# A change to a kernel

A Trainium2 kernel in raw Bass. Each change is traced through the code before it is run; then its result is given, and at the end why.

## The inputs

From the reference program:

~~~python
kernel_name = 'mk_decoder_postln_d1_seqx_r8_c1c582'
~~~

The reference program's inputs, by name, type and shape:

~~~text
x: float32 [16, 128, 128]
ctx_768: float32 [16, 128, 96]
L0_attn_Wq: float32 [128, 128]
L0_attn_Wk: float32 [128, 128]
L0_attn_Wv: float32 [128, 128]
L0_attn_Wo: float32 [128, 128]
L0_xattn_Wv: float32 [64, 128]
L0_xattn_bv: float32 [64]
L0_xattn_Wt: float32 [64, 96]
L0_xattn_bt: float32 [64]
L0_ffn_gate_w: float32 [128, 8]
L0_ffn_w1: float32 [8, 128, 512]
L0_ffn_b1: float32 [8, 512]
L0_ffn_w2: float32 [8, 512, 128]
L0_ffn_b2: float32 [8, 128]
~~~

## The kernel

This version passes the check below. Parts that the changes do not touch are left out, as marked.

~~~python
from contextlib import ExitStack
import concourse.bass as bass
from concourse import mybir
F32 = mybir.dt.float32
F16 = mybir.dt.float16
BF16 = mybir.dt.bfloat16
I32 = mybir.dt.int32
U32 = mybir.dt.uint32
ALU = mybir.AluOpType
ACT = mybir.ActivationFunctionType
AX_X = mybir.AxisListType.X
P = 128
HEADS, HD = 16, 8
EXPERTS, TOP = 8, 2
LN_EPS = 1e-5
NORM_EPS = 1e-6
COS_CAP = 1e8
TINY = 1e-30
W1_SCALE = 16.0
def decoder_layer(nc, x, xT, ctxT, w_qkvT, w_oT, w_xvT, b_v, w_tT, b_t, gate_w, w1, b1T, w2, b2, out):
    T = x.shape[0]
    TILES = T // P
    PAIRS = TILES // 2
    CD, XH = ctxT.shape[0], w_tT.shape[1]
    FF = w1.shape[2]
    FC = FF // P
    ET = 2 * P
    SLOTS = TOP * T // ET + EXPERTS - 1
    RING = 4
    assert RING % 2 == 0 and PAIRS % 2 == 0
    CAP = T + ET
    DUMMIES = EXPERTS - 1
    PADS = (EXPERTS + DUMMIES) * ET // P
    RETURN, WEIGHT = P, P + 1
    ROW = P + 2
    SCAN = HEADS * HD * HD
    x_rows = nc.dram_tensor("x_rows", (EXPERTS * CAP + DUMMIES * ET, ROW), F32, kind="Internal").ap()
    y_rows = nc.dram_tensor("y_rows", (TOP * T + PADS * P, P), F32, kind="Internal").ap()
    with ExitStack() as ctx:
        def sb(name, shape, dt=F32):
            return ctx.enter_context(nc.sbuf_tensor(name, shape, dt))
        def sem(name):
            return ctx.enter_context(nc.semaphore(name))
        wqkv = sb("wqkv", [P, 3 * P])
# ... lines 45 to 60 left out
        before = sb("before", [P, P], BF16)
        ones = sb("ones", [P, P])
        ones16 = sb("ones16", [P, P], BF16)
        half = sb("half", [P, TILES])
        iota_e = sb("iota_e", [P, EXPERTS])
# ... lines 66 to 72 left out
        padding = sb("padding", [P, PADS, ROW])
# ... lines 74 to 125 left out
        rwsum = sb("rwsum", [P, 2])
        chosen = sb("chosen", [P, 2, TOP])
        onehot = sb("onehot", [P, 2 * TOP, EXPERTS])
        member = [sb(f"member{p}", [P, 2, EXPERTS], BF16) for p in range(2)]
        macc = [sb(f"macc{p}", [P, EXPERTS], BF16) for p in range(2)]
        msum = sb("msum", [P, EXPERTS], BF16)
        place = sb("place", [P, 2, EXPERTS])
        placed = sb("placed", [P, 2 * TOP, EXPERTS])
        rowf = sb("rowf", [P, 2 * TOP])
        rowi = [sb(f"rowi{p}", [P, 2 * TOP], I32) for p in range(2)]
        pay = [sb(f"pay{p}", [P, 2, TOP, ROW]) for p in range(2)]
        cnt_i = sb("cnt_i", [P, EXPERTS], I32)
        cup_i = sb("cup_i", [P, EXPERTS], I32)
        nt_i = sb("nt_i", [P, EXPERTS], I32)
        nt = sb("nt", [P, EXPERTS])
        ntc = sb("ntc", [P, EXPERTS])
        past = sb("past", [P, SLOTS, EXPERTS])
        pnt = sb("pnt", [P, SLOTS, EXPERTS])
        ej = sb("ej", [P, SLOTS])
        first_j = sb("first_j", [P, SLOTS])
        off_j = sb("off_j", [P, SLOTS])
        off_rows = sb("off_rows", [P, SLOTS])
        row_j = sb("row_j", [P, SLOTS])
        row_i = sb("row_i", [P, SLOTS], I32)
        e_i = sb("e_i", [P, SLOTS], I32)
        def cut_up(buffer, width):
            flat = buffer[:, :, :].rearrange("p t c -> p (t c)")
            return [flat[:, r * 2 * width:(r + 1) * 2 * width].rearrange("p (t c) -> p t c", t=2) for r in range(RING)]
        xrow = cut_up(kv, ROW)
        y_sb = cut_up(prod, P)
        ridx = [sb(f"ridx{r}", [P, 2], I32) for r in range(RING)]
        wrow = [sb(f"wrow{r}", [P, 2]) for r in range(RING)]
        ysum = sb("ysum", [P, 2, P])
        xeT = [sb(f"xeT{r}", [P, 2 * ET], F16) for r in range(2)]
        g_sb = [sb(f"g_sb{r}", [P, FC * ET]) for r in range(2)]
        y_in = sb("y_in", [P, TOP, TILES, P])
        z1 = w1_raw[:, 0:TILES * P].rearrange("p (t d) -> p t d", d=P)
# ... lines 163 to 169 left out
        ps = ctx.enter_context(nc.psum_tensor("ps", [P, 8, 512], F32))
        bank = [ps[:, b, :] for b in range(8)]
        QKV = ps[:, 0:2, :]
        CUM = [bank[2], bank[3]]
        TR, MM, DOT, GATE = bank[4], bank[5], bank[6], bank[7]
        HB = [[bank[2 * h + f // 2][:, f % 2 * ET:(f % 2 + 1) * ET] for f in range(FC)] for h in range(2)]
        XB = [bank[4], bank[5]]
        YB = [bank[6], bank[7]]
        ld_wqkv, ld_w, ld_ctx, ld_big, ld_w1 = sem("ld_wqkv"), sem("ld_w"), sem("ld_ctx"), sem("ld_big"), sem("ld_w1")
        ld_x = [sem(f"ld_x{p}") for p in range(2)]
        ld_xT = [sem(f"ld_xT{p}") for p in range(2)]
        consts, vconsts = sem("consts"), sem("vconsts")
        tproj, tread, tnorm, tn2_ok, itn_ok, itnT_ps, itnT_ok, itnrow_ps, itnrow_ok = (
            sem(n) for n in ("tproj", "tread", "tnorm", "tn2_ok", "itn_ok", "itnT_ps", "itnT_ok", "itnrow_ps", "itnrow_ok"))
        w1s_ok, w1hi_ok, w1lo_ok = sem("w1s_ok"), sem("w1hi_ok"), sem("w1lo_ok")
        qkv_ps, qkv_read, phi_ok, kv_ok, kcum_ps, kcum_read, qn_ok, cum_ps, prod_ok = (
            sem(n) for n in ("qkv_ps", "qkv_read", "phi_ok", "kv_ok", "kcum_ps", "kcum_read", "qn_ok", "cum_ps", "prod_ok"))
        oT_ps, oT_ok, y_ps, y_read, mv1_ok, ve1_ok, rstd1_ok, nmr1_ok, x1_ok, x1T_ps, x1T_ok, vT_ps, vT_ok = (
            sem(n) for n in ("oT_ps", "oT_ok", "y_ps", "y_read", "mv1_ok", "ve1_ok", "rstd1_ok", "nmr1_ok", "x1_ok", "x1T_ps",
                             "x1T_ok", "vT_ps", "vT_ok"))
        dot_ps, vn2_ok, ivn_ok, dot_read, mv2_ok, ve2_ok, rstd2_ok, nmr2_ok, x2_ok, x2T_ps, x2T_ok = (
            sem(n) for n in ("dot_ps", "vn2_ok", "ivn_ok", "dot_read", "mv2_ok", "ve2_ok", "rstd2_ok", "nmr2_ok", "x2_ok",
                             "x2T_ps", "x2T_ok"))
        gate_ps, gdif_ok, gexp_ok, member_ok, macc_ok, pos_ps, pos_read, row_ok, hi_ok, low_ok = (
            sem(n) for n in ("gate_ps", "gdif_ok", "gexp_ok", "member_ok", "macc_ok", "pos_ps", "pos_read", "row_ok", "hi_ok",
                             "low_ok"))
        apart, w_ok, msum_ok = sem("apart"), sem("w_ok"), sem("msum_ok")
        sent, returns_ok = sem("sent"), sem("returns_ok")
        kept = [sem(f"kept{p}") for p in range(2)]
        scattered = [sem(f"scattered{p}") for p in range(2)]
        norm_in, st1_in, wcos_ok, r2_ok, st2_in, gate_in, row_in = (
            sem(n) for n in ("norm_in", "st1_in", "wcos_ok", "r2_ok", "st2_in", "gate_in", "row_in"))
        cnt_ps, table_ok, tsteps, filled = sem("cnt_ps"), sem("table_ok"), sem("tsteps"), sem("filled")
        ld_row = [sem(f"ld_row{r}") for r in range(RING)]
        xe_ps, xe_ok, ridx_ok, wrow_ok, h_ps, g_ok, y2_ps, y2_ok, yw_ok = (
            sem(n) for n in ("xe_ps", "xe_ok", "ridx_ok", "wrow_ok", "h_ps", "g_ok", "y2_ps", "y2_ok", "yw_ok"))
        returned = [sem(f"returned{r}") for r in range(RING)]
        GROUPS = [(0, 3), (3, 7), (7, 11), (11, 14), (14, TILES)]
        ld_y = [sem(f"ld_y{q}") for q in range(len(GROUPS))]
        POOL_GROUPS = (2, 3)
        kv_pool = sem("kv_pool")
        z1_ok, z1_pool, z_ok = sem("z1_ok"), sem("z1_pool"), sem("z_ok")
        zsteps, mv3_ok, ve3_ok, rstd3_ok, nmr3_ok, o_ok, stored = (
            sem(n) for n in ("zsteps", "mv3_ok", "ve3_ok", "rstd3_ok", "nmr3_ok", "o_ok", "stored"))
        CONSTS = 16
        VCONSTS = 5
        W_LOADS, CTX_LOADS, BIG_LOADS = 4, 3, 3
# ... lines 217 to 219 left out
        y_dram = y_rows[0:TOP * T, :].rearrange("(k t p) d -> p k t d", k=TOP, p=P)
        def pipeline(eng, step):
            for n in range(3):
                step(n, n % 2, n // 2, True, True, n >= 1, n >= 2, False)
            with eng.Fori(1, (PAIRS - 2) // 2) as i:
                step(2 * i + 1, 1, i, True, True, True, True, True)
                step(2 * i + 2, 0, i + 1, True, True, True, True, True)
            for n in range(PAIRS - 1, PAIRS + 3):
                step(n, n % 2, n // 2, n + 1 < PAIRS, n < PAIRS, n <= PAIRS, n <= PAIRS + 1, True)
        def at(n, k):
            return isinstance(n, int) and n == k
        def expert_tiles(eng, step, behind=0):
            for j in range(RING):
                step(j, 0, j)
            with eng.Fori(1, SLOTS // RING) as i:
                for r in range(RING):
                    step(RING * i + r, i, r)
            for j in range(SLOTS // RING * RING, SLOTS + behind):
                step(j, j // RING, j % RING)
        def near(j, i, r, d):
            return j + d, i + (r + d) // RING, (r + d) % RING
        def there(j):
            return not isinstance(j, int) or 0 <= j < SLOTS
        def wait_apart(eng, *pairs):
            for s, value in pairs:
                at_least(eng, s, value)
            eng.sem_inc(apart, 1)
        def at_least(eng, s, value):
            if not isinstance(value, int) or value > 0:
                eng.wait_ge(s, value)
        def pad_experts(eng, experts):
            for e in experts:
                n_e = eng.value_load(cnt_i[0:1, e:e + 1], min_val=0, max_val=T)
                eng.dma_start(x_rows[bass.ds(n_e + e * CAP, ET), :].rearrange("(t p) c -> p t c", p=P),
                              padding[:, e * ET // P:(e + 1) * ET // P, :]).then_inc(filled, 16)
        def row_of(eng, j):
            return eng.value_load(row_i[0:1, bass.ds(j, 1)], min_val=0, max_val=EXPERTS * CAP + (DUMMIES - 1) * ET)
        def outer_operands(p, t, d0, ds):
            k = phi[p][:, t, P:2 * P].rearrange("p (h d o) -> p d h o", d=HD, o=1)[:, d0:d0 + ds, :, :]
            v = v_sb[:, t, :].rearrange("p (o h e) -> p o h e", o=1, e=HD)
            o = kv[:, t, d0 * P:(d0 + ds) * P].rearrange("p (d h e) -> p d h e", d=ds, e=HD)
            return k.broadcast_to([P, ds, HEADS, HD]), v.broadcast_to([P, ds, HEADS, HD]), o
        def load_results(eng, k):
            for r in range(RING):
                eng.wait_ge(returned[r], 2 * 16 * len(range(r, SLOTS, RING)))
            for q, (t0, t1) in enumerate(GROUPS):
                eng.dma_start(y_in[:, k, t0:t1, :], y_dram[:, k, t0:t1, :]).then_inc(ld_y[q], 16)
        block = ctx.enter_context(nc.Block())
        @block.sync
        def _(sp):
            def load_xT(n, p):
                at_least(sp, qkv_ps, n - 1)
                sp.dma_start(xT_sb[p][:, :], xT_dram[:, n, :]).then_inc(ld_xT[p], 16)
            def load_x(n, p):
                at_least(sp, y_read, n - 1)
                sp.dma_start(x_sb[p][:, :, :], x_dram[:, n, :, :]).then_inc(ld_x[p], 16)
            def keep_x2(m, p):
                sp.wait_ge(x2_ok, 2 * (m + 1))
                sp.dma_start(x2_all[:, bass.ds(2 * m, 2), :], x2[p][:, :, :]).then_inc(kept[p], 16)
            sp.sem_inc(kept[0], 16)
            sp.sem_inc(kept[1], 16)
            load_xT(0, 0)
            load_xT(1, 1)
            load_x(0, 0)
            for dst, src in ((wo, w_oT), (wxv, w_xvT), (bv, b_v), (gw, gate_w)):
                sp.dma_start(dst[:, :], src).then_inc(ld_w, 16)
            sp.dma_start(w1_raw[:, :].rearrange("p (e f) -> p e f", e=EXPERTS),
                         w1.rearrange("e d f -> d e f")).then_inc(ld_w1, 16)
            sp.dma_start(w2_sb[:, :].rearrange("p (a d) -> p a d", d=P),
                         w2.rearrange("e (c p) d -> p (e c) d", p=P)).then_inc(ld_big, 16)
            sp.dma_start(b1_sb[:, :], b1T).then_inc(ld_big, 16)
            sp.dma_start(b2_sb[:, :], b2.rearrange("(a e) d -> a (e d)", a=1).broadcast_to([P, EXPERTS * P])).then_inc(ld_big, 16)
            def step(n, p, h, s0, s1, s2, s3, s4):
                if s0 and not at(n, 0):
                    load_xT(n + 1, 1 - p)
                if s1 and not at(n, 0):
                    load_x(n, p)
                if s3:
                    keep_x2(n - 2, p)
            pipeline(sp, step)
            sp.wait_ge(table_ok, 1)
            pad_experts(sp, range(0, EXPERTS, 2))
            sp.wait_ge(table_ok, 3)
            first_rows = [row_of(sp, j) for j in range(RING)]
            sp.wait_ge(filled, 16 * EXPERTS)
            for p in range(2):
                sp.wait_ge(scattered[p], 16 * (p + 2 * TOP * (PAIRS // 2)))
            def load_row(j, i, r):
                at_least(sp, xe_ps, j - RING + 1)
                at_least(sp, wrow_ok, j - RING + 1)
                row = first_rows[j] if isinstance(j, int) and j < RING else row_of(sp, j)
                sp.dma_start(xrow[r], x_rows[bass.ds(row, ET), :].rearrange("(t p) c -> p t c", p=P)).then_inc(ld_row[r], 16)
            expert_tiles(sp, load_row)
            load_results(sp, 0)
            for q, (t0, t1) in enumerate(GROUPS):
                sp.wait_ge(o_ok, t1)
                sp.dma_start(out_dram[:, t0:t1, :], o_sb[:, t0:t1, :]).then_inc(stored, 16)
            sp.wait_ge(stored, 16 * len(GROUPS))
        @block.gpsimd
        def _(pool):
# ... lines 320 to 331 left out
            pool.memset(pick[:, :, :], 1.0).then_inc(consts, 1)
            pool.memset(padding[:, :, :], 0.0).then_inc(consts, 1)
            pool.wait_ge(consts, 10)
            pool.affine_select(out=pick[:, :, :], in_=pick[:, :, :], compare_op=ALU.is_equal, fill=0.0, base=0,
# ... lines 336 to 339 left out
            pool.iota(iota_ei[:, :], [[1, EXPERTS]], base=0, channel_multiplier=0).then_inc(consts, 1)
            pool.iota(base_ei[:, :], [[CAP, EXPERTS]], base=0, channel_multiplier=0).then_inc(consts, 1)
            pool.iota(iota_ji[:, :], [[1, SLOTS]], base=0, channel_multiplier=0).then_inc(consts, 1)
            def inverse_norms():
                pool.wait_ge(tn2_ok, 1)
                pool.tensor_tensor(itn[:, :], tn2[:, :], half[:, :], ALU.pow).then_inc(itn_ok, 1)
            def rstd1_of(m):
                wait_apart(pool, (mv1_ok, 2 * (m + 1)), (nmr1_ok, m), (x1_ok, 2 * m))
                pool.tensor_scalar(ve1[:, :], mv1[:, :, 1], LN_EPS, None, ALU.add).then_inc(ve1_ok, 1)
                pool.wait_ge(ve1_ok, m + 1)
                pool.tensor_tensor(rstd1[:, :], ve1[:, :], half[:, 0:2], ALU.pow).then_inc(rstd1_ok, 1)
            def ivn_of(m):
                pool.wait_ge(vn2_ok, m + 1)
                pool.tensor_tensor(ivn[:, :], vn2[:, :], half[:, 0:2], ALU.pow).then_inc(ivn_ok, 1)
            def outer_rest(n, p):
                pool.wait_ge(qkv_read, 3 * n + 3)
                pool.wait_ge(phi_ok, n + 1)
                at_least(pool, cum_ps, 4 * n)
                k, v, o = outer_operands(p, 1, HD // 2, HD // 2)
                pool.tensor_tensor(o, k, v, ALU.mult).then_inc(kv_pool, 1)
            def rstd2_of(m, p):
                wait_apart(pool, (mv2_ok, 2 * (m + 1)), (nmr2_ok, m), (x2_ok, 2 * m))
                pool.tensor_scalar(ve2[:, :], mv2[p][:, :, 1], LN_EPS, None, ALU.add).then_inc(ve2_ok, 1)
                pool.wait_ge(ve2_ok, m + 1)
                pool.tensor_tensor(rstd2[:, :], ve2[:, :], half[:, 0:2], ALU.pow).then_inc(rstd2_ok, 1)
            def low_half(m, p):
                pool.wait_ge(hi_ok, 2 * (m + 1))
                rows16 = pay[p][:, :, :, 0:P].bitcast(F16)
                both = x2[p][:, :, :].rearrange("p t (o d) -> p t o d", o=1).broadcast_to([P, 2, TOP, P])
                pool.tensor_tensor(rows16[:, :, :, P:2 * P], both, rows16[:, :, :, 0:P], ALU.subtract).then_inc(low_ok, 1)
            def sent_before(m, p, h):
                pool.wait_ge(scattered[1 - p], 16 * (2 * TOP * (h + p) + 1 - p))
                pool.sem_inc(sent, 1)
            def scatter(m, p, tiles=(0, 1)):
                wait_apart(pool, (row_ok, m + 1), (returns_ok, m + 1), (w_ok, m + 1), (low_ok, m + 1))
                for c in range(TOP * tiles[0], TOP * (tiles[-1] + 1)):
                    pool.indirect_dma_start(x_rows, bass.IndirectOffsetOnAxis(ap=rowi[p][:, c:c + 1], axis=0),
                                            pay[p][:, c // TOP, c % TOP, :], None).then_inc(scattered[p], 16)
            def low_w1(e):
                cols = bass.ds(e * FF, FF)
                pool.wait_ge(w1hi_ok, e + 1)
                pool.tensor_tensor(w1_lo[:, cols], w1_raw[:, cols], w1_hi[:, cols], ALU.subtract).then_inc(w1lo_ok, 1)
            pool.wait_ge(consts, CONSTS)
            pool.dma_start(x_rows[EXPERTS * CAP:, :].rearrange("(r p) c -> p r c", p=P),
                           padding[:, EXPERTS * ET // P:, :]).then_inc(scattered[1], 16)
            pool.sem_inc(sent, 1)
            def step(n, p, h, s0, s1, s2, s3, s4):
                if at(n, PAIRS):
                    low_half(n - 3, 1 - p)
                    rstd1_of(n - 1)
# ... lines 390 to 393 left out
                    return
                if at(n, PAIRS + 1):
                    ivn_of(n - 2)
                    scatter(n - 4, p, [1])
# ... lines 398 to 402 left out
                    return
                if at(n, 1):
                    inverse_norms()
                if s4:
# ... lines 407 to 421 left out
            def give_back(j, i, r):
                wait_apart(pool, (yw_ok, 2 * (j + 1)), (ridx_ok, j + 1))
                for t in range(2):
                    pool.indirect_dma_start(y_rows, bass.IndirectOffsetOnAxis(ap=ridx[r][:, t:t + 1], axis=0),
                                            y_sb[r][:, t, :], None).then_inc(returned[r], 16)
            expert_tiles(pool, give_back)
            def add_choices(q):
                t0, t1 = GROUPS[q]
                pool.wait_ge(ld_y[q], 16 * TOP)
                pool.tensor_tensor(z1[:, t0:t1, :], y_in[:, 0, t0:t1, :], y_in[:, 1, t0:t1, :], ALU.add).then_inc(z1_pool, 1)
# ... lines 432 to 439 left out
        def _(pe):
            def ctx_project():
                pe.wait_ge(ld_ctx, 16 * CTX_LOADS)
                for c in range(T // 512):
                    pe.matmul(bank[4 + c][0:XH, :], wt[:, :], ctx_sb[:, c * 512:(c + 1) * 512],
                              start=True, stop=True).then_inc(tproj, 1)
            def ctx_norms():
                pe.wait_ge(tread, 2 * (T // 512))
                for b in range(TILES):
                    last = pe.matmul(GATE[:, b:b + 1], tsq[:, b * P:(b + 1) * P], ones[0:XH, 0:1], start=True, stop=True)
                last.then_inc(tnorm, 1)
            def ctx_turn():
                pe.wait_ge(itn_ok, 1)
                pe.wait_ge(consts, CONSTS)
                pe.transpose(DOT[0:TILES, 0:P], itn[:, :], ident[:, :]).then_inc(itnT_ps, 1)
            def ctx_row(c):
                pe.wait_ge(itnT_ok, 1)
                at_least(pe, itnrow_ok, c - 1)
                for b in range(4):
                    last = pe.matmul([DOT, GATE][c % 2][:, b * P:(b + 1) * P], pick[:, 4 * c + b, :], itnT[:, :],
                                     start=True, stop=True)
                last.then_inc(itnrow_ps, 1)
            def project(n, p, h):
                if at(n, 0):
                    pe.wait_ge(ld_wqkv, 16)
                pe.wait_ge(ld_xT[p], 16 * (h + 1))
                at_least(pe, qkv_read, 3 * n)
                at_least(pe, kcum_read, n)
                for t in range(2):
                    last = pe.matmul(QKV[:, t, 0:3 * P], xT_sb[p][:, t * P:(t + 1) * P], wqkv[:, :], start=True, stop=True)
                last.then_inc(qkv_ps, 1)
            def cum_k(n, p):
                if at(n, 0):
                    pe.wait_ge(consts, 8)
                pe.wait_ge(phi_ok, n + 1)
                pe.wait_ge(qkv_read, 3 * (n + 1))
                for t in range(2):
                    last = pe.matmul(QKV[:, t, 3 * P:4 * P], upto[:, :], phi[p][:, t, P:2 * P], start=True, stop=True)
                last.then_inc(kcum_ps, 1)
            def cum_kv(n, u):
                pe.wait_ge(kv_ok, 2 * n + u // 2 + 1)
                if u == 3:
                    pe.wait_ge(kv_pool, n + 1)
                at_least(pe, prod_ok, 4 * n + u - 1)
                pe.matmul(CUM[u % 2][:, :], upto[:, :], kv[:, u // 2, (u % 2) * 512:(u % 2 + 1) * 512],
                          start=True, stop=True).then_inc(cum_ps, 1)
            def attend(m, t):
                pe.wait_ge(prod_ok, 4 * m + 2 * t + 2)
                at_least(pe, oT_ok, m)
                for d in range(HD):
                    last = pe.matmul(TR[:, t * P:(t + 1) * P], prod[:, t, d * P:(d + 1) * P], ident[:, :],
                                     start=(d == 0), stop=(d == HD - 1))
                last.then_inc(oT_ps, 1)
            def out_proj(m, early=False):
                pe.wait_ge(oT_ok, m + 1)
                if early:
                    pe.wait_ge(x2T_ok, m - 1)
                else:
                    at_least(pe, vT_ok, 2 * m)
                for t in range(2):
                    last = pe.matmul(MM[:, t * P:(t + 1) * P], oT[:, t * P:(t + 1) * P], wo[:, :], start=True, stop=True)
                last.then_inc(y_ps, 1)
            def turn_x1(m, p):
                pe.wait_ge(x1_ok, 2 * (m + 1))
                at_least(pe, dot_read, m)
                for t in range(2):
                    last = pe.transpose(DOT[:, t * P:(t + 1) * P], x1[p][:, t, :], ident[:, :])
                last.then_inc(x1T_ps, 1)
            def cross_v(m, turned, late=False):
                pe.wait_ge(x1T_ok, m + 1)
                pe.wait_ge(y_read, PAIRS if late else m + 1)
                if turned:
                    at_least(pe, x2T_ok, m)
                pe.matmul(MM[0:XH, 0:2 * P], wxv[:, :], x1T[:, :], start=True, stop=True).then_inc(vT_ps, 1)
            def cross_dots(m):
                pe.wait_ge(vT_ok, 2 * (m + 1))
                for t in range(2):
                    pe.matmul(DOT[:, 2 * P + t:2 * P + t + 1], vsq[:, t * P:(t + 1) * P], ones[0:XH, 0:1], start=True, stop=True)
                    last = pe.matmul(DOT[:, t * P:(t + 1) * P], vT[:, t * P:(t + 1) * P],
                                     tT[:, bass.ds(2 * P * m + t * P, P)], start=True, stop=True)
                last.then_inc(dot_ps, 1)
            def turn_x2(m, p):
                pe.wait_ge(x2_ok, 2 * (m + 1))
                pe.wait_ge(vT_ok, 2 * PAIRS if isinstance(m, int) and m >= PAIRS - 2 else 2 * (m + 1))
                pe.wait_ge(y_read, min(m + 2, PAIRS) if isinstance(m, int) else m + 2)
                for t in range(2):
                    last = pe.transpose(MM[:, t * P:(t + 1) * P], x2[p][:, t, :], ident[:, :])
                last.then_inc(x2T_ps, 1)
            def gate(m):
                pe.wait_ge(x2T_ok, m + 1)
                pe.wait_ge(pos_read, m + 1)
                for t in range(2):
                    last = pe.matmul(GATE[:, t * EXPERTS:(t + 1) * EXPERTS], x2T[:, t * P:(t + 1) * P], gw[:, :],
                                     start=True, stop=True)
                last.then_inc(gate_ps, 1)
            def positions(m, p):
                pe.wait_ge(member_ok, m + 1)
                pe.wait_ge(macc_ok, m + 1)
                for t in range(2):
                    o = GATE[:, (2 + t) * EXPERTS:(3 + t) * EXPERTS]
                    pe.matmul(o, before[:, :], member[p][:, t, :], start=True, stop=False)
                    if t == 1:
                        pe.matmul(o, ones16[:, :], member[p][:, 0, :], start=False, stop=False)
                    last = pe.matmul(o, ones16[:, :], macc[p][:, :], start=False, stop=True)
                last.then_inc(pos_ps, 1)
            def step(n, p, h, s0, s1, s2, s3, s4):
                if at(n, PAIRS):
                    attend(n - 1, 0)
                    turn_x2(n - 3, 1 - p)
                    turn_x1(n - 2, p)
                    attend(n - 1, 1)
                    gate(n - 3)
                    out_proj(n - 1, early=True)
                    cross_v(n - 2, True, late=True)
                    cross_dots(n - 2)
                    positions(n - 3, 1 - p)
                    return
                if at(n, PAIRS + 1):
                    turn_x1(n - 2, p)
                    cross_v(n - 2, False, late=True)
                    cross_dots(n - 2)
                    turn_x2(n - 3, 1 - p)
                    gate(n - 3)
                    positions(n - 3, 1 - p)
                    return
                if at(n, 1):
                    pe.wait_ge(ld_w, 16 * W_LOADS)
                if at(n, 2):
                    pe.wait_ge(itnrow_ok, 4)
                if s1:
# ... lines 570 to 580 left out
                if s4:
                    gate(n - 3)
                if at(n, 1):
                    ctx_turn()
                if s1:
# ... lines 586 to 613 left out
            pe.wait_ge(vconsts, VCONSTS)
            pe.wait_ge(macc_ok, PAIRS + 1)
            pe.wait_ge(pos_read, PAIRS + 1)
            pe.matmul(GATE[:, 0:EXPERTS], ones16[:, :], macc[PAIRS % 2][:, :], start=True, stop=True).then_inc(cnt_ps, 1)
            pe.wait_ge(w1hi_ok, EXPERTS)
            pe.wait_ge(w1lo_ok, EXPERTS)
            pe.wait_ge(ld_big, 16 * BIG_LOADS)
            pe.wait_ge(table_ok, 3)
            def turn_rows(j, i, r):
                pe.wait_ge(ld_row[r], 16 * (i + 1))
                at_least(pe, xe_ok, j - 1)
                for c in range(2):
                    for t in range(2):
                        half_row = xrow[r][:, t, 0:P].bitcast(F16)[:, c * P:(c + 1) * P]
                        last = pe.transpose(XB[r % 2][:, (2 * c + t) * P // 2:(2 * c + t + 1) * P // 2].bitcast(F16),
                                            half_row, ident16[:, :])
                last.then_inc(xe_ps, 1)
            def expert_of(j):
                return pe.value_load(e_i[0:1, bass.ds(j, 1)], min_val=0, max_val=EXPERTS - 1)
# ... lines 633 to 652 left out
            def expert_tile(j, i, r):
                if there(j + 1):
                    turn_rows(*near(j, i, r, 1))
                if there(j):
                    experts[r] = expert_of(j)
                    layer1(j, i, r, experts[r])
                if there(j - 1):
                    layer2(*near(j, i, r, -1), experts[r - 1] if r else expert_of(j - 1))
# ... lines 661 to 663 left out
        def _(act):
# ... lines 665 to 669 left out
            def ctx_out():
                act.wait_ge(ld_ctx, 16 * CTX_LOADS)
                for c in range(T // 512):
                    act.wait_ge(tproj, c + 1)
                    cols = slice(c * 512, (c + 1) * 512)
                    act.activation(tT[:, cols], bank[4 + c][0:XH, :], ACT.Identity, bias=bt[:, :]).then_inc(tread, 1)
                    act.activation(tsq[:, cols], bank[4 + c][0:XH, :], ACT.Square, bias=bt[:, :]).then_inc(tread, 1)
            def ctx_turned():
                act.wait_ge(itnT_ps, 1)
                act.activation(itnT[:, :], DOT[0:TILES, 0:P], ACT.Copy).then_inc(itnT_ok, 1)
            def ctx_row_out(c):
                act.wait_ge(itnrow_ps, c + 1)
                act.activation(itn_row[:, c * 512:(c + 1) * 512], [DOT, GATE][c % 2][:, :], ACT.Copy).then_inc(itnrow_ok, 1)
            def qkv_out(n):
                act.wait_ge(qkv_ps, n + 1)
                at_least(act, phi_ok, n)
                act.activation(e_qk[:, :, :], QKV[:, :, 0:2 * P], ACT.Exp).then_inc(qkv_read, 1)
                act.activation(r_qk[:, :, :], QKV[:, :, 0:2 * P], ACT.Relu).then_inc(qkv_read, 1)
                at_least(act, kv_ok, 2 * n)
                at_least(act, kv_pool, n)
                act.activation(v_sb[:, :, :], QKV[:, :, 2 * P:3 * P], ACT.Copy).then_inc(qkv_read, 1)
            def oT_out(m):
                act.wait_ge(oT_ps, 2 * (m + 1))
                at_least(act, y_ps, m)
                act.activation(oT[:, :], TR[:, 0:2 * P], ACT.Copy).then_inc(oT_ok, 1)
            def norm1(m, p):
                act.wait_ge(nmr1_ok, m + 1)
                act.wait_ge(rstd1_ok, m + 1)
                at_least(act, r2_ok, m - 1)
                for t in range(2):
                    act.activation(x1[p][:, t, :], r1[:, t, :], ACT.Identity, bias=nmr1[:, t:t + 1],
                                   scale=rstd1[:, t:t + 1]).then_inc(x1_ok, 1)
            def x1T_out(m):
                act.wait_ge(x1T_ps, m + 1)
                at_least(act, vT_ps, m)
                act.activation(x1T[:, :], DOT[:, 0:2 * P], ACT.Copy).then_inc(x1T_ok, 1)
            def v_out(m):
                act.wait_ge(vT_ps, m + 1)
                at_least(act, dot_ps, m)
                act.activation(vT[:, :], MM[0:XH, 0:2 * P], ACT.Identity, bias=bv[:, :]).then_inc(vT_ok, 1)
                act.activation(vsq[:, :], MM[0:XH, 0:2 * P], ACT.Square, bias=bv[:, :]).then_inc(vT_ok, 1)
            def norm2(m, p, i):
                act.wait_ge(nmr2_ok, m + 1)
                act.wait_ge(rstd2_ok, m + 1)
                act.wait_ge(kept[p], 16 * (i + 1))
                for t in range(2):
                    act.activation(x2[p][:, t, :], r2[p][:, t, :], ACT.Identity, bias=nmr2[:, t:t + 1],
                                   scale=rstd2[:, t:t + 1]).then_inc(x2_ok, 1)
            def x2T_out(m):
                act.wait_ge(x2T_ps, m + 1)
                act.activation(x2T[:, :], MM[:, 0:2 * P], ACT.Copy).then_inc(x2T_ok, 1)
            def high_half(m, p):
                act.wait_ge(x2_ok, 2 * (m + 1))
                act.wait_ge(sent, m + 1)
                for t in range(2):
                    act.activation(pay[p][:, t, :, 0:P // 2].bitcast(F16),
                                   x2[p][:, t, :].rearrange("p (a c) -> p a c", a=1).broadcast_to([P, TOP, P]),
                                   ACT.Copy).then_inc(hi_ok, 1)
            def gate_exp(m):
                act.wait_ge(gdif_ok, m + 1)
                act.activation(gexp[:, :, :], gdif[:, :, :], ACT.Exp).then_inc(gexp_ok, 1)
            def cosine_scale(m):
                act.wait_ge(ivn_ok, m + 1)
                for t in range(2):
                    act.activation(wcos[:, t, :], itn_row[:, bass.ds(2 * P * m + t * P, P)], ACT.Copy,
                                   scale=ivn[:, t:t + 1]).then_inc(wcos_ok, 1)
            def high_w1(e):
                if at(e, 0):
                    act.wait_ge(ld_w1, 16)
                cols = bass.ds(e * FF, FF)
                act.activation(w1_raw[:, cols], w1_raw[:, cols], ACT.Copy, scale=W1_SCALE).then_inc(w1s_ok, 1)
                act.wait_ge(w1s_ok, e + 1)
                act.activation(w1_hi[:, cols], w1_raw[:, cols], ACT.Copy).then_inc(w1hi_ok, 1)
            def step(n, p, h, s0, s1, s2, s3, s4):
# ... lines 744 to 776 left out
                if s3:
                    cosine_scale(n - 2)
                if at(n, 1):
                    ctx_turned()
                    ctx_row_out(0)
                if s2:
                    oT_out(n - 1)
                if at(n, 1):
                    ctx_row_out(1)
                if s0:
                    qkv_out(n + 1)
                if at(n, 1):
                    ctx_row_out(2)
                    ctx_row_out(3)
                if s3:
                    norm2(n - 2, p, h - 1)
                if s2:
                    norm1(n - 1, 1 - p)
            qkv_out(0)
            ctx_out()
            pipeline(act, step)
            act.preload_act_table(ACT.Gelu)
            act.wait_ge(table_ok, 1)
            pad_experts(act, range(1, EXPERTS, 2))
            act.wait_ge(table_ok, 3)
            act.wait_ge(ld_big, 16 * BIG_LOADS)
            def gelu(j, i, r):
                e = act.value_load(e_i[0:1, bass.ds(j, 1)], min_val=0, max_val=EXPERTS - 1)
                act.wait_ge(h_ps, j + 1)
                at_least(act, y2_ps, j - 1)
                for f in range(FC):
                    act.activation(g_sb[r % 2][:, f * ET:(f + 1) * ET], HB[r % 2][f], ACT.Gelu,
                                   bias=b1_sb[:, bass.ds(e * FC + f, 1)], scale=1.0 / W1_SCALE).then_inc(g_ok, 1)
            expert_tiles(act, gelu)
            load_results(act, 1)
            for q, (t0, t1) in enumerate(GROUPS):
# ... lines 813 to 818 left out
        def _(dve):
            def link(s, count, ins):
                ins.then_inc(s, 1)
                dve.wait_ge(s, count)
            dve.memset(ones16[:, :], 1.0).then_inc(vconsts, 1)
            dve.sem_inc(pos_read, 1)
            dve.memset(macc[0][:, :], 0.0).then_inc(macc_ok, 1)
            def more_constants():
                dve.wait_ge(consts, CONSTS)
                dve.tensor_copy(ident16[:, :], ident[:, :]).then_inc(vconsts, 1)
                dve.tensor_copy(iota_e[:, :], iota_ei[:, :]).then_inc(vconsts, 1)
                dve.tensor_copy(base_e[:, :], base_ei[:, :]).then_inc(vconsts, 1)
                dve.tensor_copy(iota_j[:, :], iota_ji[:, :]).then_inc(vconsts, 1)
                dve.wait_ge(vconsts, VCONSTS)
            def ctx_norms_out():
                dve.wait_ge(tnorm, 1)
                dve.tensor_scalar(tn2[:, :], GATE[:, 0:TILES], TINY, None, ALU.max).then_inc(tn2_ok, 1)
            def features(n, p):
                dve.wait_ge(qkv_read, 3 * n + 2)
                dve.scalar_tensor_tensor(out=phi[p][:, :, :], in0=e_qk[:, :, :], scalar=1.0, in1=r_qk[:, :, :],
                                         op0=ALU.min, op1=ALU.add).then_inc(phi_ok, 1)
            def outer(n, p, t, parts=1):
                dve.wait_ge(qkv_read, 3 * n + 3)
                dve.wait_ge(phi_ok, n + 1)
                k, v, o = outer_operands(p, t, 0, HD // parts)
                dve.tensor_tensor(o, k, v, ALU.mult).then_inc(kv_ok, 1)
            def q_dot_sum(n, p):
                dve.wait_ge(kcum_ps, n + 1)
                dve.tensor_tensor(qk[:, :, :], phi[p][:, :, 0:P], QKV[:, :, 3 * P:4 * P], ALU.mult).then_inc(kcum_read, 1)
            def norm_sum(n):
                dve.wait_ge(kcum_read, n + 1)
                dve.tensor_reduce(norm[:, :], qk[:, :, :].rearrange("p t (h d) -> p (t h) d", d=HD), AX_X,
                                  ALU.add).then_inc(norm_in, 1)
            def norm_floor(n):
                dve.wait_ge(norm_in, 3 * n + 1)
                dve.tensor_scalar(normf[:, :], norm[:, :], NORM_EPS, None, ALU.max).then_inc(norm_in, 1)
            def norm_inverse(n):
                dve.wait_ge(norm_in, 3 * n + 2)
                dve.reciprocal(rnorm[:, :], normf[:, :]).then_inc(norm_in, 1)
            def normalize_q(n, p):
                dve.wait_ge(norm_in, 3 * n + 3)
                dve.tensor_tensor(qn[:, :, :].rearrange("p t (h d) -> p (t h) d", d=HD),
                                  phi[p][:, :, 0:P].rearrange("p t (h d) -> p t h d", d=HD),
                                  rnorm[:, :].rearrange("p (t h o) -> p t h o", t=2, o=1).broadcast_to([P, 2, HEADS, HD]),
                                  ALU.mult).then_inc(qn_ok, 1)
# ... lines 864 to 874 left out
            def residual1(m, p, h):
                dve.wait_ge(y_ps, m + 1)
                dve.wait_ge(ld_x[p], 16 * (h + 1))
                at_least(dve, x1_ok, 2 * m)
                dve.tensor_tensor(r1[:, :, :], MM[:, 0:2 * P].rearrange("p (t d) -> p t d", t=2), x_sb[p][:, :, :],
                                  ALU.add).then_inc(y_read, 1)
            def stats1(m, t):
                dve.wait_ge(y_read, m + 1)
                dve.bn_stats(st1[:, t, :], r1[:, t, :]).then_inc(st1_in, 1)
            def moments1(m):
                wait_apart(dve, (st1_in, 2 * (m + 1)), (ve1_ok, m))
                for t in range(2):
                    dve.bn_aggr(mv1[:, t, :], st1[:, t, :]).then_inc(mv1_ok, 1)
            def shift1(m):
                dve.wait_ge(rstd1_ok, m + 1)
                dve.wait_ge(mv1_ok, 2 * (m + 1))
                dve.scalar_tensor_tensor(out=nmr1[:, :], in0=mv1[:, :, 0], scalar=-1.0, in1=rstd1[:, :],
                                         op0=ALU.mult, op1=ALU.mult).then_inc(nmr1_ok, 1)
            def cross_norm(m):
                dve.wait_ge(dot_ps, m + 1)
                dve.tensor_scalar(vn2[:, :], DOT[:, 2 * P:2 * P + 2], TINY, None, ALU.max).then_inc(vn2_ok, 1)
            def cosines(m):
                dve.wait_ge(wcos_ok, 2 * (m + 1))
                dve.scalar_tensor_tensor(out=ucos[:, :, :], in0=wcos[:, :, :], scalar=COS_CAP,
                                         in1=DOT[:, 0:2 * P].rearrange("p (t d) -> p t d", t=2),
                                         op0=ALU.min, op1=ALU.mult).then_inc(dot_read, 1)
            def residual2(m, p):
                dve.wait_ge(dot_read, m + 1)
                dve.wait_ge(x1_ok, 2 * (m + 1))
                at_least(dve, x2_ok, 2 * m)
                dve.tensor_tensor(r2[p][:, :, :], ucos[:, :, :], x1[p][:, :, :], ALU.add).then_inc(r2_ok, 1)
            def stats2(m, p, t):
                dve.wait_ge(r2_ok, m + 1)
                dve.bn_stats(st2[:, t, :], r2[p][:, t, :]).then_inc(st2_in, 1)
            def moments2(m, p):
                wait_apart(dve, (st2_in, 2 * (m + 1)), (ve2_ok, m))
                for t in range(2):
                    dve.bn_aggr(mv2[p][:, t, :], st2[:, t, :]).then_inc(mv2_ok, 1)
            def shift2(m, p):
                dve.wait_ge(rstd2_ok, m + 1)
                dve.wait_ge(mv2_ok, 2 * (m + 1))
                at_least(dve, x2_ok, 2 * m)
                dve.scalar_tensor_tensor(out=nmr2[:, :], in0=mv2[p][:, :, 0], scalar=-1.0, in1=rstd2[:, :],
                                         op0=ALU.mult, op1=ALU.mult).then_inc(nmr2_ok, 1)
            def over_experts(a):
                return a[:, :].rearrange("p (t o) -> p t o", o=1).broadcast_to([P, 2, EXPERTS])
            logits = GATE[:, 0:2 * EXPERTS].rearrange("p (t e) -> p t e", t=2)
            G = 12
            def gate_max(m):
                dve.wait_ge(gate_ps, m + 1)
                dve.tensor_reduce(gmax[:, :], logits, AX_X, ALU.max).then_inc(gate_in, 1)
            def gate_shift(m):
                dve.wait_ge(gate_in, G * m + 1)
                dve.tensor_tensor(gdif[:, :, :], logits, over_experts(gmax), ALU.subtract).then_inc(gdif_ok, 1)
            def gate_sum(m):
                dve.wait_ge(gexp_ok, m + 1)
                dve.tensor_reduce(gsum[:, :], gexp[:, :, :], AX_X, ALU.add).then_inc(gate_in, 1)
            def gate_inverse(m):
                dve.wait_ge(gate_in, G * m + 2)
                dve.reciprocal(rgsum[:, :], gsum[:, :]).then_inc(gate_in, 1)
            def gate_scores(m):
                dve.wait_ge(gate_in, G * m + 3)
                dve.tensor_tensor(score[:, :, :], gexp[:, :, :], over_experts(rgsum), ALU.mult).then_inc(gate_in, 1)
            def gate_top(m):
                wait_apart(dve, (gate_in, G * m + 4))
                for t in range(2):
                    dve.max(top8[:, t, :], score[:, t, :]).then_inc(gate_in, 1)
            def gate_index(m):
                wait_apart(dve, (gate_in, G * m + 6))
                for t in range(2):
                    dve.max_index(idx8[:, t, :], top8[:, t, :], score[:, t, :]).then_inc(gate_in, 1)
            def gate_chosen(m):
                dve.wait_ge(gate_in, G * m + 8)
                dve.tensor_copy(chosen[:, :, :], idx8[:, :, 0:TOP]).then_inc(gate_in, 1)
            def gate_weight_sum(m):
                dve.wait_ge(gate_in, G * m + 6)
                dve.tensor_tensor(wsum[:, :], top8[:, :, 0], top8[:, :, 1], ALU.add).then_inc(gate_in, 1)
            def gate_onehot(m):
                dve.wait_ge(gate_in, G * m + 9)
                dve.tensor_tensor(
                    onehot[:, :, :],
                    iota_e[:, :].rearrange("p (o e) -> p o e", o=1).broadcast_to([P, 2 * TOP, EXPERTS]),
                    chosen[:, :, :].rearrange("p t (k o) -> p (t k) o", o=1).broadcast_to([P, 2 * TOP, EXPERTS]),
                    ALU.is_equal).then_inc(gate_in, 1)
            def gate_weight_inverse(m):
                dve.wait_ge(gate_in, G * m + 10)
                dve.reciprocal(rwsum[:, :], wsum[:, :]).then_inc(gate_in, 1)
            def gate_members(m, p):
                dve.wait_ge(gate_in, G * m + 11)
                hot = onehot[:, :, :].rearrange("p (t k) e -> p t k e", k=TOP)
                dve.tensor_tensor(member[p][:, :, :], hot[:, :, 0, :], hot[:, :, 1, :], ALU.add).then_inc(member_ok, 1)
            def gate_weights(m, p):
                dve.wait_ge(gate_in, G * m + 12)
                dve.tensor_tensor(pay[p][:, :, :, WEIGHT], top8[:, :, 0:TOP],
                                  rwsum[:, :].rearrange("p (t o) -> p t o", o=1).broadcast_to([P, 2, TOP]),
                                  ALU.mult).then_inc(w_ok, 1)
            def members_sum(m, p):
                dve.wait_ge(member_ok, m + 1)
                dve.tensor_tensor(msum[:, :], member[p][:, 0, :], member[p][:, 1, :], ALU.add).then_inc(msum_ok, 1)
            def members_count(m, p):
                dve.wait_ge(msum_ok, m + 1)
                dve.tensor_tensor(macc[1 - p][:, :], macc[p][:, :], msum[:, :], ALU.add).then_inc(macc_ok, 1)
            def return_rows(m, p):
                dve.wait_ge(sent, m + 1)
                dve.tensor_copy(pay[p][:, :, :, RETURN].bitcast(I32), returns[:, bass.ds(2 * m, 2), :]).then_inc(returns_ok, 1)
            def row_base(m):
                dve.wait_ge(pos_ps, m + 1)
                dve.tensor_tensor(place[:, :, :], GATE[:, 2 * EXPERTS:4 * EXPERTS].rearrange("p (t e) -> p t e", t=2),
                                  base_e[:, :].rearrange("p (o e) -> p o e", o=1).broadcast_to([P, 2, EXPERTS]),
                                  ALU.add).then_inc(pos_read, 1)
            def row_pick(m):
                dve.wait_ge(pos_read, m + 2)
                dve.tensor_tensor(
                    placed[:, :, :].rearrange("p (t k) e -> p t k e", k=TOP),
                    onehot[:, :, :].rearrange("p (t k) e -> p t k e", k=TOP),
                    place[:, :, :].rearrange("p t (o e) -> p t o e", o=1).broadcast_to([P, 2, TOP, EXPERTS]),
                    ALU.mult).then_inc(row_in, 1)
            def row_sum(m):
                dve.wait_ge(row_in, 2 * m + 1)
                dve.tensor_reduce(rowf[:, :], placed[:, :, :], AX_X, ALU.add).then_inc(row_in, 1)
            def row_index(m, p):
                dve.wait_ge(row_in, 2 * m + 2)
                dve.tensor_copy(rowi[p][:, :], rowf[:, :]).then_inc(row_ok, 1)
            def step(n, p, h, s0, s1, s2, s3, s4):
                m2, m3, m4 = n - 1, n - 2, n - 3
                if at(n, PAIRS):
# ... lines 1001 to 1019 left out
                    members_sum(m4, 1 - p)
                    members_count(m4, 1 - p)
                    cross_norm(m3)
                    row_base(m4)
                    row_pick(m4)
                    row_sum(m4)
                    row_index(m4, 1 - p)
                    cosines(m3)
                    residual2(m3, p)
                    stats2(m3, p, 0)
                    stats2(m3, p, 1)
                    moments2(m3, p)
                    shift2(m3, p)
                    return
                if at(n, PAIRS + 1):
                    cross_norm(m3)
                    return_rows(m4, 1 - p)
                    cosines(m3)
                    residual2(m3, p)
                    gate_max(m4)
                    stats2(m3, p, 0)
                    gate_shift(m4)
                    stats2(m3, p, 1)
                    gate_sum(m4)
                    moments2(m3, p)
# ... lines 1045 to 1142 left out
            dve.wait_ge(cnt_ps, 1)
            dve.tensor_copy(cnt_i[:, :], GATE[:, 0:EXPERTS]).then_inc(table_ok, 1)
            dve.wait_ge(table_ok, 1)
            link(tsteps, 1, dve.tensor_scalar(cup_i[:, :], cnt_i[:, :], float(ET - 1), None, ALU.add))
            link(tsteps, 2, dve.tensor_scalar(nt_i[:, :], cup_i[:, :], ET.bit_length() - 1, None, ALU.logical_shift_right))
# ... lines 1148 to 1159 left out
            link(tsteps, 11, dve.scalar_tensor_tensor(out=row_j[:, :], in0=ej[:, :], scalar=float(CAP), in1=off_rows[:, :],
                                              op0=ALU.mult, op1=ALU.add))
            dve.tensor_copy(row_i[:, :], row_j[:, :]).then_inc(table_ok, 1)
            dve.tensor_scalar(e_i[:, :], ej[:, :], float(EXPERTS - 1), None, ALU.min).then_inc(table_ok, 1)
            dve.wait_ge(table_ok, 3)
            dve.wait_ge(ld_big, 16 * BIG_LOADS)
            def take(j, i, r):
                dve.wait_ge(xe_ps, j + 1)
                at_least(dve, h_ps, j - 1)
                dve.tensor_copy(xeT[r % 2][:, :], XB[r % 2][:, 0:ET].bitcast(F16)).then_inc(xe_ok, 1)
            def take_returns(j, i, r):
                dve.wait_ge(ld_row[r], 16 * (i + 1))
                at_least(dve, returned[r], 2 * 16 * i)
                dve.tensor_copy(ridx[r][:, :], xrow[r][:, :, RETURN].bitcast(I32)).then_inc(ridx_ok, 1)
                dve.tensor_copy(wrow[r][:, :], xrow[r][:, :, WEIGHT]).then_inc(wrow_ok, 1)
            def give(j, i, r):
# ... lines 1176 to 1185 left out
            def expert_tile(j, i, r):
                if there(j + 1):
                    take(*near(j, i, r, 1))
                if there(j - 1):
                    give(*near(j, i, r, -1))
                if there(j):
                    take_returns(j, i, r)
            take(0, 0, 0)
            expert_tiles(dve, expert_tile, behind=1)
            for p in range(2):
                dve.wait_ge(kept[p], 16 * (PAIRS // 2 + 1))
            def shift3(q):
                t0, t1 = GROUPS[q]
                dve.wait_ge(rstd3_ok, q + 1)
                dve.scalar_tensor_tensor(out=nmr3[:, t0:t1], in0=mv3[:, t0:t1, 0], scalar=-1.0, in1=rstd3[:, t0:t1],
                                         op0=ALU.mult, op1=ALU.mult).then_inc(nmr3_ok, 1)
# ... lines 1202 to 1220 left out
def kernel(x, ctx_768, L0_attn_Wq, L0_attn_Wk, L0_attn_Wv, L0_attn_Wo, L0_xattn_Wv, L0_xattn_bv, L0_xattn_Wt, L0_xattn_bt,
# ... lines 1222 to 1225 left out
    def flat(a):
        a = np.asarray(a)
        return a.reshape(-1, a.shape[-1])
    def columns(a):
        return np.ascontiguousarray(np.asarray(a).T)
    batch, seq, hidden = np.shape(x)
    experts, ff = np.shape(L0_ffn_b1)
# ... lines 1233 to 1249 left out
    ins = {n: nc.dram_tensor(f"{n}_dram", a.shape, mybir.dt.from_np(a.dtype), kind="ExternalInput").ap()
           for n, a in arrays.items()}
    out = nc.dram_tensor("out_dram", (batch * seq, hidden), mybir.dt.float32, kind="ExternalOutput").ap()
# ... lines 1253 to 1256 left out
~~~

## The check

Each version is built for the chip and then run in the instruction-level simulator with its race detector on. The run must end, and the outputs must be finite and agree with the reference within bounds. A version can fail by a data race, a semaphore race, a deadlock, NaN or inf, wrong values, a read of memory that it has not written, or a refusal by the build. The simulator fills memory that was never written with NaN and refuses most reads of bytes that still belong to an earlier tile. The race detector takes semaphore waits and drains, with what follows from them, as order. Queue order serves between TensorE's matmuls and transposes, except in the row-tile case below; on another engine it does not order a compute instruction's write after an earlier compute instruction's read, whatever the distance. It also counts as data races, when nothing orders them, two engines on one PSUM bank and 32-partition quadrant, reads included; two matmuls from different row tiles of one tiling mode into one bank and quadrant; and two Pool instructions in which different Q7 cores both read or both write the same 16 partitions, the cores being counted from each operand's start partition. A wait on an engine's compute instruction covers its earlier compute instructions. Most reads of SBUF or PSUM bytes last written under another tensor's name are refused, padding included.

## Change 1, to the kernel above

~~~diff
--- before.py
+++ after.py
@@ -29,6 +29,8 @@
     RING = 4
     assert RING % 2 == 0 and PAIRS % 2 == 0
     CAP = T + ET
+    LEFT = 2
+    FILL = (2 * LEFT * P + ET) // ET
     DUMMIES = EXPERTS - 1
     PADS = (EXPERTS + DUMMIES) * ET // P
     RETURN, WEIGHT = P, P + 1
@@ -135,6 +137,7 @@
         rowi = [sb(f"rowi{p}", [P, 2 * TOP], I32) for p in range(2)]
         pay = [sb(f"pay{p}", [P, 2, TOP, ROW]) for p in range(2)]
         cnt_i = sb("cnt_i", [P, EXPERTS], I32)
+        early_i = sb("early_i", [P, EXPERTS], I32)
         cup_i = sb("cup_i", [P, EXPERTS], I32)
         nt_i = sb("nt_i", [P, EXPERTS], I32)
         nt = sb("nt", [P, EXPERTS])
@@ -199,6 +202,7 @@
         scattered = [sem(f"scattered{p}") for p in range(2)]
         norm_in, st1_in, wcos_ok, r2_ok, st2_in, gate_in, row_in = (
             sem(n) for n in ("norm_in", "st1_in", "wcos_ok", "r2_ok", "st2_in", "gate_in", "row_in"))
+        early_ps, early_ok = sem("early_ps"), sem("early_ok")
         cnt_ps, table_ok, tsteps, filled = sem("cnt_ps"), sem("table_ok"), sem("tsteps"), sem("filled")
         ld_row = [sem(f"ld_row{r}") for r in range(RING)]
         xe_ps, xe_ok, ridx_ok, wrow_ok, h_ps, g_ok, y2_ps, y2_ok, yw_ok = (
@@ -247,11 +251,12 @@
         def at_least(eng, s, value):
             if not isinstance(value, int) or value > 0:
                 eng.wait_ge(s, value)
-        def pad_experts(eng, experts):
-            for e in experts:
-                n_e = eng.value_load(cnt_i[0:1, e:e + 1], min_val=0, max_val=T)
-                eng.dma_start(x_rows[bass.ds(n_e + e * CAP, ET), :].rearrange("(t p) c -> p t c", p=P),
-                              padding[:, e * ET // P:(e + 1) * ET // P, :]).then_inc(filled, 16)
+        def pad_experts(eng):
+            for e in range(EXPERTS):
+                n_e = eng.value_load(early_i[0:1, e:e + 1], min_val=0, max_val=T - 2 * LEFT * P)
+                for k in range(FILL):
+                    eng.dma_start(x_rows[bass.ds(n_e + e * CAP + k * ET, ET), :].rearrange("(t p) c -> p t c", p=P),
+                                  padding[:, e * ET // P:(e + 1) * ET // P, :]).then_inc(filled, 16)
         def row_of(eng, j):
             return eng.value_load(row_i[0:1, bass.ds(j, 1)], min_val=0, max_val=EXPERTS * CAP + (DUMMIES - 1) * ET)
         def outer_operands(p, t, d0, ds):
@@ -294,14 +299,14 @@
                     load_xT(n + 1, 1 - p)
                 if s1 and not at(n, 0):
                     load_x(n, p)
+                if at(n, PAIRS + 3 - LEFT):
+                    sp.wait_ge(early_ok, 1)
+                    pad_experts(sp)
                 if s3:
                     keep_x2(n - 2, p)
             pipeline(sp, step)
-            sp.wait_ge(table_ok, 1)
-            pad_experts(sp, range(0, EXPERTS, 2))
             sp.wait_ge(table_ok, 3)
             first_rows = [row_of(sp, j) for j in range(RING)]
-            sp.wait_ge(filled, 16 * EXPERTS)
             for p in range(2):
                 sp.wait_ge(scattered[p], 16 * (p + 2 * TOP * (PAIRS // 2)))
             def load_row(j, i, r):
@@ -371,6 +376,8 @@
                 pool.wait_ge(scattered[1 - p], 16 * (2 * TOP * (h + p) + 1 - p))
                 pool.sem_inc(sent, 1)
             def scatter(m, p, tiles=(0, 1)):
+                if at(m, PAIRS - LEFT):
+                    pool.wait_ge(filled, 16 * EXPERTS * FILL)
                 wait_apart(pool, (row_ok, m + 1), (returns_ok, m + 1), (w_ok, m + 1), (low_ok, m + 1))
                 for c in range(TOP * tiles[0], TOP * (tiles[-1] + 1)):
                     pool.indirect_dma_start(x_rows, bass.IndirectOffsetOnAxis(ap=rowi[p][:, c:c + 1], axis=0),
@@ -553,6 +560,9 @@
                     cross_v(n - 2, True, late=True)
                     cross_dots(n - 2)
                     positions(n - 3, 1 - p)
+                    pe.wait_ge(macc_ok, PAIRS - LEFT + 1)
+                    pe.matmul(GATE[:, 4 * EXPERTS:5 * EXPERTS], ones16[:, :], macc[(PAIRS - LEFT) % 2][:, :],
+                              start=True, stop=True).then_inc(early_ps, 1)
                     return
                 if at(n, PAIRS + 1):
                     turn_x1(n - 2, p)
@@ -796,8 +806,6 @@
             ctx_out()
             pipeline(act, step)
             act.preload_act_table(ACT.Gelu)
-            act.wait_ge(table_ok, 1)
-            pad_experts(act, range(1, EXPERTS, 2))
             act.wait_ge(table_ok, 3)
             act.wait_ge(ld_big, 16 * BIG_LOADS)
             def gelu(j, i, r):
@@ -1029,6 +1037,8 @@
                     stats2(m3, p, 0)
                     stats2(m3, p, 1)
                     moments2(m3, p)
+                    dve.wait_ge(early_ps, 1)
+                    dve.tensor_copy(early_i[:, :], GATE[:, 4 * EXPERTS:5 * EXPERTS]).then_inc(early_ok, 1)
                     shift2(m3, p)
                     return
                 if at(n, PAIRS + 1):
~~~

### Trace

1. The hunks, in order.
 - `LEFT = 2` and `FILL = (2 * LEFT * P + ET) // ET` are added: (512 + 256) // 256 = 3.
 - SBUF `early_i` is added, [128, 8] int32.
 - Semaphores `early_ps` and `early_ok` are added.
 - `pad_experts` now reads `early_i`, covers all eight experts and issues three DMAs each into `x_rows`, incrementing `filled`.
 - SP: padding moves into the pipeline at n = PAIRS + 1; the later `table_ok` 1 and `filled` waits go.
 - Pool: `scatter` at m = PAIRS - 2 waits for `filled` 16·8·3 = 384.
 - PE: at n = PAIRS, after `positions`, a matmul goes into `GATE[:, 32:40]` (bank 7) from `macc[(PAIRS - LEFT) % 2]`.
 - ACT: its half of the padding is removed.
 - DVE: at n = PAIRS, between `moments2` and `shift2`, `GATE[:, 32:40]` is copied to `early_i`.

2. Do three blocks cover what is needed? With c rows counted early for expert e, the two remaining pairs add at most 512 rows. The final count is at most c + 512, and the last tile needs padding up to at most c + 768. Three blocks of 256 from c reach exactly c + 768. With c at most T - 512, the end is at most T + 256 = CAP, so expert e never runs into expert e + 1. The three blocks of an expert are disjoint. Size and bounds hold.

3. Does the early count hold the right pairs? `macc_ok` is 1 after the memset, and `members_count(m)` raises it to m + 2. The matmul waits for `PAIRS - LEFT + 1` = PAIRS - 1, which is `members_count(PAIRS - 3)`. PAIRS is even, so that m is odd, p = 1, and it writes `macc[1 - p]` = `macc[0]`. The matmul reads `macc[(PAIRS - 2) % 2]` = `macc[0]`. Pairs 0 to PAIRS - 3 are counted, leaving exactly two. With PAIRS = 8, for instance: wait value 7, set by `members_count(5)`. The count is right.

4. Is `macc[0]` overwritten during that read? `members_count(PAIRS - 2)` has p = 0 and writes `macc[1]`. The next writer of `macc[0]` is `members_count(PAIRS - 1)`, later on DVE than `dve.wait_ge(early_ps, 1)`. That wait closes it.

5. Operands: ones16 and macc are both BF16, output is eight fp32 columns of one bank, start and stop set. The DVE copy takes PSUM fp32 to SBUF int32, the same form as the `cnt_i` copy. `start=True` clears the written bits of bank 7, but the `positions` groups ended before it on PE, and none is open. By the Trainium skill's PSUM page only bits are cleared, not data, so the logits' and positions' values survive. Legal.

6. Can the early matmul and DVE touch bank 7 at once? PE at n = PAIRS ends:
 `positions(n - 3, 1 - p)`, then `pe.wait_ge(macc_ok, PAIRS - LEFT + 1)`, then `pe.matmul(GATE[:, 4 * EXPERTS:5 * EXPERTS], ...)`.
 DVE at n = PAIRS runs `members_sum(m4)`, `members_count(m4)`, `cross_norm(m3)`, `row_base(m4)`, with m4 = PAIRS - 3. `row_base` starts with `dve.wait_ge(pos_ps, m + 1)` and reads `GATE[:, 2 * EXPERTS:4 * EXPERTS]`, bank 7, all four quadrants.
 With PAIRS = 8: `positions(5)` raises `pos_ps` to 6, which releases `row_base(5)`. PE meanwhile needs `macc_ok` ≥ 7, already supplied by `members_count(5)`, which stands before `row_base` on DVE and which DVE can finish before it. `positions(5)` itself waited only for `macc_ok` 6.

7. Does some other edge order the pair? For read before write, PE would need a wait that covers `row_base`, such as `pos_read` ≥ m + 2 = PAIRS - 1 = 7. PE's only wait between `positions(5)` and the matmul is on `macc_ok`, whose value 7 precedes `row_base`. Waits earlier than `positions(5)` cannot help, since `row_base(5)` follows `pos_ps` 6. For write before read, `row_base` waits on `pos_ps` 6, raised by the last matmul of `positions`, before the early matmul; `early_ps` is waited for only after `moments2`. Neither direction is ordered.
 The columns differ, 16:32 against 32:40, but the Trainium skill's PSUM page says that a TensorE write and a VectorE read of one bank and quadrant collide at whatever addresses, with an error and wrong data. The existing final count, by contrast, waits for both `macc_ok` PAIRS + 1 and `pos_read` PAIRS + 1 before writing GATE. The early one has only the first kind. This is a bank conflict.

8. Is the copy to `early_i` safe from the next PE write of GATE? That is `gate(PAIRS - 2)` at n = PAIRS + 1, waiting for `x2T_ok` PAIRS - 1 and `pos_read` PAIRS - 1. The second names `row_base`, ahead of the copy. The first comes from `x2T_out(PAIRS - 2)`, after `turn_x2`, after `x2_ok`, after `norm2`'s wait on `nmr2_ok` PAIRS - 1, from `shift2(PAIRS - 2)`. That `shift2` stands after the copy on DVE, so its completion covers it. Closed.

9. Could it deadlock? SP at PAIRS + 1 waits for `early_ok`, from DVE at PAIRS, which waits for PE at PAIRS, which needs DVE's `members_count(PAIRS - 3)` and `cross_dots(PAIRS - 2)`, the latter fed by ACT's `v_out`. None of the printed links leads back to a scatter of pair PAIRS - 2 or to SP's padding. The ACT step and the Pool calls for the last pairs are partly left out. No cycle appears.

10. DRAM order: scatters of pairs up to PAIRS - 3 use rows below c, disjoint from the padding even where they overlap in time, such as `scatter(n - 4, p, [1])` at PAIRS + 1. Pair PAIRS - 2 waits for all 384 of `filled`, the full total of 24 DMAs, so its overwriting is ordered; pair PAIRS - 1 follows if its call comes later on Pool, a call left out. SP's loads wait for the scattered totals, which follow from that wait, so dropping SP's `filled` wait is covered. `padding` was written by Pool before `consts` reached 16, which DVE waits for in `more_constants`, ahead of `early_ok`.

11. Weighing: counts, ranges, DRAM order and the gate reuse hold up. The early matmul into bank 7 against `row_base`'s read has no edge either way and exists on every run, since both instructions are always issued. The forecast is a data race reported as a PSUM bank conflict at n = PAIRS.

Verdict before the run: it fails with a data race (chance of passing: 4 in 100).

### Result

The version failed with a data race.

~~~text
PsumBankConflict: PSUM bank conflict (core 0): PE WRITE(ps) and the earlier DVE READ(ps) both use PSUM bank 7, partitions 0-31, and nothing orders them: the earlier instruction is DVE instruction #329 and engine PE is only synchronized with DVE instructions through #327.
Prior Instruction I-4269 : DVE TensorTensor wait:S[pos_ps]>=6 out=[dt.float32@place_set:[[16, 128], [1, 16]]] in=[dt.float32@ps_set+3600:[[4096, 128], [1, 16]], dt.float32@base_e_set:[[8, 128], [0, 2], [1, 8]]] op=AluOpType.add  update:S[pos_read]++1
Current Instruction I-1658 :  PE Matmult wait:S[macc_ok]>=7 out=[dt.float32@ps_set+3616:[[4096, 128], [1, 8]]] in=[dt.bfloat16@macc0_set:[[8, 128], [1, 8]], dt.bfloat16@ones16_set:[[128, 128], [1, 128]]] start_tensor_calc=True stop_tensor_calc=True tile_size=(128, 128) tile_position=(0, 0)  update:S[early_ps]++1
~~~

## Trying a fix

Steps 6 and 7 found this fault: I-4269 is `row_base(PAIRS - 3)`, reading bank 7 after `pos_ps` 6. I-1658 is the early matmul, waiting only for `macc_ok` 7. The repair has to supply PE's missing wait for `pos_read` 7, which is `PAIRS - LEFT + 1`.

~~~diff
--- before.py
+++ after.py
@@ -562,4 +562,5 @@
                     positions(n - 3, 1 - p)
                     pe.wait_ge(macc_ok, PAIRS - LEFT + 1)
+                    pe.wait_ge(pos_read, PAIRS - LEFT + 1)
                     pe.matmul(GATE[:, 4 * EXPERTS:5 * EXPERTS], ones16[:, :], macc[(PAIRS - LEFT) % 2][:, :],
                               start=True, stop=True).then_inc(early_ps, 1)
~~~

`pos_read` starts at 1 and `row_base(PAIRS - 3)` raises it to PAIRS - 1, so the new wait puts that read before the matmul. `row_base` needs only `pos_ps` from `positions`, already issued, and `early_ps` is awaited later on DVE, so no cycle arises. The next `pos_read` increment needs later PE work. Remaining risk is a second fault in the padding's order against the scatters, whose last calls are left out; the printed waits cover it. Chance of passing: 88 in 100.

The patched version passed the check.

The run confirms, in the simulator and not on a chip, that the patch cures the race and that padding and scatters pass as ordered. The run includes the left-out calls, but it does not show the reader where they stand, and the forecast on the order of the padding and the last scatters rested partly on them. The early padding is kept whole; given up is only the overlap of the early matmul with `row_base`'s read. The new wait also implies `macc_ok` 7, since `members_count` precedes `row_base` on DVE, so it could have replaced the old wait.

## Why change 1 failed

The deciding rule is the check's: two engines on one PSUM bank and quadrant need an order between them, whatever the columns. The Trainium skill's PSUM page states the same for the chip. Before the change the only count was the final one, and its wait for `pos_read` PAIRS + 1 protected `GATE`.

A chip would be harmed whenever the two overlap: that page reports an error and wrong read data, here row positions. No chip run shows it (not run).

The trace in hindsight. The forecast was right. Steps 6 and 7 decided it and hold: they named the pair, the wait that comes too early and the missing one.

The pass of the patched version settles, for the check, the doubts on deadlock, padding range and DRAM order (steps 2, 9, 10). It also agrees with step 8, which closed the later `gate(PAIRS - 2)` write through `shift2` without a further wait.

Steps 4, 9 and 10 leaned partly on left-out calls: where DVE runs `members_count(PAIRS - 1)` and `more_constants`, and the Pool and ACT steps for the last pairs.

To carry over. When a change adds a TensorE write into a PSUM bank that another engine still reads, check that the write and each such read of the same bank and quadrant are ordered one way or the other, even when the columns are disjoint. To put the read first, the write has to wait, directly or through a chain of waits, for that read or for a later compute instruction or drain of the reading engine; a wait on an earlier one is not enough.
